# A change to a kernel

A Trainium2 kernel in raw Bass. Each change is traced through the code before it is run; then its result is given, and at the end why.

## The inputs

From the reference program:

~~~python
kernel_name = 'mk_seq_postln_d1_jaxref_r4_1a40e1'
_drawn_inputs = setup_inputs
def setup_inputs(seed: int=0):
    np.random.seed(seed)
    _w = jnp.asarray
    def _L0_attn_setup():
        import jax, jax.numpy as jnp
        import numpy as np
        import math
        B, N, E, D = (4, 2048, 256, 64)
        key = jax.random.key(seed)
        kx, kq, kk, kv, ko = jax.random.split(key, 5)
        x = jax.random.normal(kx, (B, N, E), dtype=jnp.float32)
        wq = jnp.sign(jax.random.normal(kq, (D, E), dtype=jnp.float32)) / math.sqrt(E)
        wk = jnp.sign(jax.random.normal(kk, (D, E), dtype=jnp.float32)) / math.sqrt(E)
        wv = jnp.sign(jax.random.normal(kv, (D, E), dtype=jnp.float32)) / math.sqrt(E)
        wo = jnp.sign(jax.random.normal(ko, (E, D), dtype=jnp.float32)) / math.sqrt(D)
        return {'x': x, 'wq': wq, 'wk': wk, 'wv': wv, 'wo': wo}
    _L0_attn_in = _L0_attn_setup()
    def _L0_ffn_setup():
        import jax, jax.numpy as jnp
        import numpy as np
        D_IN, D_HID = (256, 1024)
        def _ternary(key, shape):
            return jax.random.randint(key, shape, -1, 2).astype(jnp.float32)
        def _tlin(x, w, s):
            return jnp.einsum('bsi,oi->bso', x, w) * s
        key = jax.random.key(seed)
        ks = jax.random.split(key, 12)
        inv = lambda fan: 1.0 / np.sqrt(fan).astype(np.float32)
        return {'x': jax.random.normal(ks[0], (4, 512, D_IN), dtype=jnp.float32), 'w1_w': _ternary(ks[1], (D_HID, D_IN)), 'w1_s': jax.random.uniform(ks[2], (D_HID,), dtype=jnp.float32) * inv(D_IN), 'w2_w': _ternary(ks[3], (D_HID, D_IN)), 'w2_s': jax.random.uniform(ks[4], (D_HID,), dtype=jnp.float32) * inv(D_IN), 'h1_w': _ternary(ks[5], (D_HID, D_HID)), 'h1_s': jax.random.uniform(ks[6], (D_HID,), dtype=jnp.float32) * inv(D_HID), 'h2_w': _ternary(ks[7], (D_HID, D_HID)), 'h2_s': jax.random.uniform(ks[8], (D_HID,), dtype=jnp.float32) * inv(D_HID), 'w3_w': _ternary(ks[9], (D_IN, D_HID)), 'w3_s': jax.random.uniform(ks[10], (D_IN,), dtype=jnp.float32) * inv(D_HID)}
    _L0_ffn_in = _L0_ffn_setup()
    _d = {'L0_attn_x': _L0_attn_in['x'], 'L0_attn_wq': _L0_attn_in['wq'], 'L0_attn_wk': _L0_attn_in['wk'], 'L0_attn_wv': _L0_attn_in['wv'], 'L0_attn_wo': _L0_attn_in['wo'], 'L0_ffn_w1_w': _L0_ffn_in['w1_w'], 'L0_ffn_w1_s': _L0_ffn_in['w1_s'], 'L0_ffn_w2_w': _L0_ffn_in['w2_w'], 'L0_ffn_w2_s': _L0_ffn_in['w2_s'], 'L0_ffn_h1_w': _L0_ffn_in['h1_w'], 'L0_ffn_h1_s': _L0_ffn_in['h1_s'], 'L0_ffn_h2_w': _L0_ffn_in['h2_w'], 'L0_ffn_h2_s': _L0_ffn_in['h2_s'], 'L0_ffn_w3_w': _L0_ffn_in['w3_w'], 'L0_ffn_w3_s': _L0_ffn_in['w3_s']}
    _x0 = _d['L0_attn_x']
    _d['L0_attn_x'] = jax.random.normal(jax.random.fold_in(jax.random.key(seed), 1), (1, 4096, 256), dtype=_x0.dtype)
    del _x0
    return _d
def setup_inputs(seed=0):
    import zlib
    import numpy as np
    out = dict(_drawn_inputs(seed))
    spreads = {}
    factors = {'L0_ffn_w1_w': 8.0,
     'L0_ffn_w1_s': 8.0,
     'L0_ffn_w2_w': 8.0,
     'L0_ffn_w2_s': 8.0,
     'L0_ffn_h1_w': 8.0,
     'L0_ffn_h1_s': 8.0,
     'L0_ffn_h2_w': 8.0,
     'L0_ffn_h2_s': 8.0,
     'L0_ffn_w3_w': 8.0,
     'L0_ffn_w3_s': 8.0}
    for name, (base, spread) in spreads.items():
        noise = np.random.default_rng([zlib.crc32(name.encode()), seed]).standard_normal(out[name].shape)
        drawn = base * np.exp(spread * noise) if base else spread * noise
        out[name] = jnp.asarray(drawn.astype(out[name].dtype))
    for name, factor in factors.items():
        out[name] = (out[name] * factor).astype(out[name].dtype)
    return out
~~~

## The kernel

This version passes the check below. Parts that the changes do not touch are left out, as marked.

~~~python
import math
import concourse.bass as bass
from concourse import mybir
from contextlib import ExitStack
P = 128
TOK, E, D, HID = 4096, 256, 64, 1024
BLK = 512
NB = TOK // BLK
NP = NB // 2
TPB = BLK // P
EC = E // P
HC = HID // P
HALF = HID // 2
KH = HC // 2
# ... lines 15 to 18 left out
W1_AT, W2_AT = 0, EC * HID
NPROD = 7
USES = 18
SLOTS = 3
# ... lines 23 to 29 stand in the diff
    return sum(2 if kind == "sums" else 1 for kind, _ in BIT_ORDER[:upto])
WARM_START = 7
# ... lines 32 to 38 stand in the diff
def homes(p, l):
    a, b, c, d, e, f = quarters(p)
    return (a, b, c, d, e, f) if l == 0 else (f, e, b, a, c, d)
def slot_of(p, u):
# ... lines 43 to 49 left out
def build(nc, xT_in, xr_in, wkv_src, wq_in, wo_in, w1_in, w2_in, h1_in, h2_in, w3_src, sc_in, s3_in, out):
    f32, f32r, i32, u16 = mybir.dt.float32, mybir.dt.float32r, mybir.dt.int32, mybir.dt.uint16
    ALU, ACT, AX = mybir.AluOpType, mybir.ActivationFunctionType, mybir.AxisListType
    ctx = ExitStack()
    with ctx:
        def sem(name):
            return ctx.enter_context(nc.semaphore(name))
        width = {f32: 4, f32r: 4, i32: 4, mybir.dt.bfloat16: 2, mybir.dt.uint8: 1}
        first = -(-nc.sbuf_base // 32) * 32
        top = [first]
        def sb(name, shape, dt=f32):
            at = top[0]
            top[0] = at + -(-math.prod(shape[1:]) * width[dt] // 32) * 32
            assert top[0] <= nc.sbuf_usable_end
            return nc.alloc_sbuf_tensor_at(name, shape, dt, offset=at)
        def over(name, at, shape, dt=f32):
            return nc.alloc_sbuf_tensor_at(name, shape, dt, offset=at)
        w12 = sb("w12", [P, 2 * EC * HID], f32r)
        w3_at = top[0]
        w3 = sb("w3", [P, HC, E], f32r)
        ring = sb("ring", [P, SLOTS, KH, HALF], f32r)
        q_at = top[0]
        quarter = [sb(f"quarter{i}", [P, KH, BLK]) for i in range(6)]
        u_at = top[0]
# ... lines 74 to 83 stand in the diff
        junk = sb("junk", [P, 2 * WCH], mybir.dt.uint8)
        T1s = sb("T1s", [2 * D, 2, E], f32r)
        s3b = sb("s3b", [P, E])
        sc = sb("sc", [P, 4, HC])
# ... lines 88 to 97 left out
        lowf = sb("lowf", [P, 4, BITS])
        fsum = sb("fsum", [1, FLAGS])
        flag = sb("flag", [1, FLAGS], i32)
# ... lines 101 to 106 left out
        wq = over("wq", q_at + 2 * 8192, [P, EC, 2 * D])
        wqr = over("wqr", q_at + 2 * 8192 + 1024, [P, EC, 2 * D], f32r)
        xT = [over(f"xT{f}", r_at + 4096 * f, [P, TPB * E]) for f in range(NB)]
        xhi = [over(f"xhi{i}", x1T_at + 4096 * i, [P, EC, BLK], f32r) for i in range(4)]
# ... lines 111 to 117 stand in the diff
        ps = ctx.enter_context(nc.psum_tensor("ps", [P, 8, BLK], f32))
        A, B = 0, 4
        w12_dram = nc.dram_tensor("w12_dram", (P, 2 * EC * HID), f32, kind="Internal").ap()
        q_dram = nc.dram_tensor("q_dram", (P, NB - 4, BLK), f32, kind="Internal").ap()
        w3_dram = nc.dram_tensor("w3_dram", (P, HC * E), f32, kind="Internal").ap()
# ... lines 123 to 132 left out
        unit_in = [sem(f"unit_in{i}") for i in range(NU)]
        unit_out = [sem(f"unit_out{i}") for i in range(NU)]
# ... lines 135 to 137 left out
        combo_step, combos_made, bits_done = sem("combo_step"), sem("combos_made"), sem("bits_done")
        flagsum, fsum_done, flag_done = sem("flagsum"), sem("fsum_done"), sem("flag_done")
# ... lines 140 to 143 left out
        op_tile, op_ready, tr_ready = sem("op_tile"), sem("op_ready"), sem("tr_ready")
        trhi_done, trlo_done = sem("trhi_done"), sem("trlo_done")
        l1_tile, silu_done, h_made = sem("l1_tile"), sem("silu_done"), sem("h_made")
        t_done, hi_done, lo_done = sem("t_done"), sem("hi_done"), sem("lo_done")
        lo_tail, shift_half, shift_done = sem("lo_tail"), sem("shift_half"), sem("shift_done")
        prod, cp_done, add_done, gelu_done = sem("prod"), sem("cp_done"), sem("add_done"), sem("gelu_done")
# ... lines 150 to 176 left out
        def n_add(L, i, j):
            return 12 * L + 4 * i + j + 1
# ... lines 179 to 183 left out
        UNIT_STORED = 32
        def rows_bank(b):
            if b < NB - 2:
                return A + 2 * (b % 2)
            return B + 2 * (b % 2)
        def rows_of(b):
            at = rows_bank(b)
            return ps[:, at:at + 2, :].rearrange("p a n -> p (a n)").rearrange("p (t e) -> p t e", e=E)
        def tail_rows(q):
            return ps[:, (B + 2, B + 3, A, A + 1)[q], 0:E]
        def tiles_of(x):
            return x.rearrange("p (t c n) -> p c t n", c=EC, t=TPB)
# ... lines 196 to 203 stand in the diff
            sources = (h1_in, h2_in)
            def load_xT(f):
                sp.dma_start(xT[f][:, :], xT_in[:, f * TPB * E:(f + 1) * TPB * E]).then_inc(xT_here[f], 16)
            def store_q(b):
                sp.wait_ge(q_raw, b - 1)
                sp.dma_start(q_dram[:, b - 4, :], q_stage[b - 4][:, :]).then_inc(q_stored, 16)
            def load_q(b):
                sp.wait_ge(q_stored, 16 * (NB - 4))
                sp.dma_start(xr[:, b % 4, 0:BLK], q_dram[:, b - 4, :]).then_inc(xf_in[b % 4], 16)
            def load_rows(b):
                sp.dma_start(xr[:, b % 4, :], xr_in[:, b * TPB * E:(b + 1) * TPB * E]).then_inc(xf_in[b % 4], 16)
            def relay_w12(i):
                at = i * EC * HID
                sp.dma_start(w12_dram[:, at:at + EC * HID], (w1_in, w2_in)[i]).then_inc(w12_relayed[i], 16)
            def load_w12(i):
                at = i * EC * HID
                sp.wait_ge(w12_relayed[i], 16)
                sp.dma_start(w12[:, at:at + EC * HID].bitcast(f32), w12_dram[:, at:at + EC * HID]).then_inc(w12_in[i], 16)
            def relay_hidden(l):
                src = sources[l].rearrange("p (h i n) -> p h i n", h=2, i=KH)[:, :, :, 0:HALF]
                for h in range(2):
                    sp.dma_start(combos[:, l, 5 + h, :, :], src[:, h, :, :]).then_inc(hidden_relayed[l], 16)
            def load_unit(i):
                if i >= 6:
                    sp.wait_ge(l1_tile, 2 * HC * (i - 5))
                src = sources[i // KH].rearrange("p (h i n) -> p h i n", h=2, i=KH)[:, :, i % KH, :]
                sp.dma_start(unit[i][:, :, :].rearrange("p (h a) n -> p h (a n)", h=2), src).then_inc(unit_in[i], 16)
            def store_unit(i):
                sp.wait_ge(combos_made, i + 1)
                sp.dma_start(combos[:, i // KH, 0:4, i % KH, :], unit[i][:, :, :]).then_inc(unit_out[i], 16)
                sp.dma_start(combos[:, i // KH, 4, i % KH, :], beside[i][:, :]).then_inc(unit_out[i], 16)
            def load_ring(g):
                L, n = g // NPROD, g % NPROD
                if g >= SLOTS:
                    sp.wait_ge(prod, n_prod((g - SLOTS) // NPROD, (g - SLOTS) % NPROD, KH - 1))
                if L < 2 and n == 0:
                    sp.wait_ge(hidden_relayed[L], 32)
                if L < 2 and n == 2:
                    for i in range(L * KH, (L + 1) * KH):
                        sp.wait_ge(unit_out[i], UNIT_STORED)
                sp.dma_start(ring[:, g % SLOTS, :, :].bitcast(f32), combos[:, L % 2, combo_of[n], :, :]).then_inc(ring_in[g % SLOTS], 16)
            def store_block(b):
                if b == NB - 2:
                    sp.wait_ge(tail_norm, TPB)
                else:
                    sp.wait_ge(norm_done[1], b + 1)
                sp.dma_start(out[:, b * TPB * E:(b + 1) * TPB * E], xr[:, b % 4, :]).then_inc(stored[b % 2], 16)
            sp.dma_start(xT[0][:, 0:E], xT_in[:, 0:E]).then_inc(x_first, 16)
            sp.dma_start(xT[0][:, E:TPB * E], xT_in[:, E:TPB * E]).then_inc(xT_here[0], 16)
# ... lines 253 to 255 left out
            for dst, src in ((wo[:, :], wo_in), (sc[:, :, :], sc_in), (s3b[:, :], s3_in.partition_broadcast(P))):
                sp.dma_start(dst, src).then_inc(cst_in, 16)
# ... lines 258 to 284 left out
            sp.dma_start(w3_dram, w3_src).then_inc(w3_relayed, 16)
            for p in range(NP):
# ... lines 287 to 293 left out
                if p > 0:
                    store_block(2 * p - 1)
                    if p < NP - 1:
                        sp.wait_ge(stored[0], 16 * p)
                        load_q(2 * p + 2)
                load_ring(g + 5)
                if 0 < p < NP - 1:
                    sp.wait_ge(stored[1], 16 * p)
# ... lines 302 to 304 left out
                load_ring(g + 6)
                if p == 0:
                    store_unit(6)
# ... lines 308 to 313 stand in the diff
                        store_unit(7)
                    load_ring(g + n)
                    if p == 0 and n == 9:
                        sp.wait_ge(w3_relayed, 16)
                        sp.wait_ge(unit_out[5], UNIT_STORED)
                        sp.wait_ge(bits_done, n_bits("sums", 5))
                        sp.dma_start(w3[:, :, :].rearrange("p k e -> p (k e)").bitcast(f32), w3_dram).then_inc(w3_in, 16)
            store_block(NB - 2)
            for q in range(TPB):
                sp.wait_ge(*((tile_norm[1], q + 1) if q < TPB - 1 else (last_norm[1], 1)))
                at = (NB - 1) * TPB * E + q * E
                sp.dma_start(out[:, at:at + E], xr[:, 3, q * E:(q + 1) * E]).then_inc(stored[1], 16)
            sp.wait_ge(stored[0], NP * 16)
            sp.wait_ge(stored[1], (NP - 1 + TPB) * 16)
        @block.gpsimd
        def _(pool):
# ... lines 330 to 337 left out
            nc.gpsimd.memset(lowf[:, :, :], 0.0).then_inc(made, 1)
            pool.wait_ge(made, 7)
            def combine(i):
# ... lines 341 to 348 stand in the diff
                pool.wait_ge(combo_step, 3 * i + 1)
                nc.gpsimd.tensor_tensor(w21, w21, w22, ALU.add).then_inc(combo_step, 1)
                pool.wait_ge(combo_step, 3 * i + 2)
                nc.gpsimd.tensor_tensor(w11, w21, w11, ALU.subtract).then_inc(combo_step, 1)
                pool.wait_ge(combo_step, 3 * i + 3)
                nc.gpsimd.tensor_tensor(w12_, w12_, w11, ALU.subtract).then_inc(combos_made, 1)
# ... lines 355 to 384 left out
            def quarter_made(p, l, which, c):
                if l == 0:
                    pool.wait_ge(h_made, HC * (2 * p + which // 2) + KH * (which % 2) + c + 1)
                else:
                    pool.wait_ge(gelu_done, n_gelu(2 * p, (0, 1, 3, 2)[which], c))
            def differences(p, l):
                L = 2 * p + l
                x11, _, x12, x22, t2 = (quarter[i] for i in homes(p, l)[:5])
                for c in range(KH):
# ... lines 394 to 400 left out
                    elif p > 0:
                        pool.wait_ge(lo_done, n_split(p - 1, 16, c))
                    else:
                        pool.wait_ge(unit_out[0], UNIT_STORED)
                        pool.wait_ge(bits_done, n_bits("sums", 0))
# ... lines 406 to 416 left out
            combine(0)
            inverse_deviation_tilewise(0)
            combine(1)
            inverse_deviation(0, 1)
# ... lines 421 to 432 stand in the diff
                        combine(i)
                differences(p, 1)
                if p < NP - 1:
# ... lines 436 to 445 left out
        def _(act):
            taken = [0]
            def bits(src, s, col):
                if taken[0]:
                    act.wait_ge(bits_done, taken[0])
                taken[0] += 1
                n = math.prod(src.shape[1:])
                dst = junk[:, 0:n] if len(src.shape) == 2 else junk[:, 0:n].rearrange("p (a n) -> p a n", a=src.shape[1])
                nc.scalar.activation(dst, src, ACT.Copy, accum_out=lowf[:, s, col:col + 1]).then_inc(bits_done, 1)
            def bits_of_wq():
                bits(low_halves(wq[:, :, :].rearrange("p c n -> p (c n)")), 0, BITS - 1)
# ... lines 457 to 462 left out
                nc.scalar.copy(xhi[f % 4].rearrange("p c (t n) -> p c t n", t=TPB), tiles_of(xT[f])).then_inc(xhi_done, 1)
            def bits_of_w12(i):
                act.wait_ge(w12_in[i // EC], 16)
# ... lines 466 to 478 stand in the diff
            def raw_q(b):
                act.wait_ge(q_ready, b + 1)
                nc.scalar.copy(xr[:, b, 0:BLK] if b < 4 else q_stage[b - 4][:, :], ps[:, Q_BANK[b], :]).then_inc(q_raw, 1)
            def hi_of_q(b):
                if b < 2:
                    act.wait_ge(q_ready, b + 1)
                else:
# ... lines 486 to 493 stand in the diff
            def hi_of_transposed(b, bank):
                act.wait_ge(tr_ready, b + 1)
                if b in (2, 3):
                    act.wait_ge(unit_out[b + 4], UNIT_STORED)
                for c in range(EC):
                    nc.scalar.copy(x1T[b % 2][:, 0, c, :], ps[:, bank + c, :]).then_inc(trhi_done, 1)
# ... lines 500 to 503 left out
            def silu(beta, j, base):
                act.wait_ge(l1_tile, 2 * HC * beta + 2 * j + 1)
                if beta > 0 or j >= 2:
                    act.wait_ge(h_made, HC * beta + j - 1)
                if beta == 2 and j == 0:
                    act.wait_ge(unit_out[6], UNIT_STORED)
                    act.wait_ge(unit_out[7], UNIT_STORED)
                nc.scalar.activation(sg[:, j % 2, :], ps[:, base + (2 * j) % 4, :], ACT.Silu, scale=sc[:, 0, j:j + 1]).then_inc(silu_done, 1)
            def slot_free(p, u):
# ... lines 513 to 516 left out
                if p < 0:
                    if u == USES - 1:
                        act.wait_ge(unit_out[1], UNIT_STORED)
                        act.wait_ge(unit_out[2], UNIT_STORED)
                elif u < 2 * NPROD:
                    act.wait_ge(prod, n_prod(2 * p + u // NPROD, u % NPROD, KH - 1))
                elif u < 16:
                    act.wait_ge(w3a, p + 1)
                elif u == 16:
# ... lines 526 to 528 left out
            def hi(p, u, c):
# ... lines 530 to 532 left out
                elif n in (2, 3, 4, 5):
                    act.wait_ge(t_done, n_t(L, t_of(n, c)))
                elif u < NPROD:
                    beta, at = {0: (2 * p, 0), 1: (2 * p, KH), 6: (2 * p + 1, KH)}[n]
                    act.wait_ge(h_made, HC * beta + at + c + 1)
# ... lines 538 to 541 left out
            def copy_out(L, i, j):
# ... lines 543 to 545 left out
                elif L > 0:
                    act.wait_ge(gelu_done, n_gelu(L - 1, 3 if i == 0 else 2, j))
                if i == 0 and L == 0:
                    act.wait_ge(unit_out[3], UNIT_STORED)
                if i == 2 and L == 0:
                    act.wait_ge(unit_out[4], UNIT_STORED)
                    act.wait_ge(bits_done, n_bits("sums", 4))
                if i == 2 and L % 2 == 0 and L > 0:
                    act.wait_ge(sum_done[1], L)
                nc.scalar.copy(U[:, 1 if i == 2 else 0, j, :], ps[:, B + j, :]).then_inc(cp_done, 1)
            def gelu(p, l, i, j):
# ... lines 557 to 559 left out
                if i == 0:
                    act.wait_ge(add_done, n_add(L, 0, j))
# ... lines 562 to 564 left out
                    elif p > 0:
                        act.wait_ge(lo_done, n_split(p - 1, 17, j))
                    else:
                        for i in range(KH):
                            act.wait_ge(unit_out[i], UNIT_STORED)
                elif i == 1:
                    act.wait_ge(prod, n_prod(L, 4, j))
                    src, dst = ps[:, B + j, :], t2
                    act.wait_ge(lo_done, n_split(p, u0 + 2, j))
                    act.wait_ge(t_done, n_t(L, 15))
                elif i == 2:
                    act.wait_ge(add_done, n_add(L, 1, j))
                    src, dst = U[:, 1, j, :], x11
                    act.wait_ge(lo_done, n_split(p, u0 + 3, j))
                else:
                    act.wait_ge(add_done, n_add(L, 2, j))
# ... lines 581 to 583 left out
            def hidden(p, l):
                L, u0 = 2 * p + l, NPROD * l
                more = p < NP - 1
                for j in range(KH):
                    copy_out(L, 0, j)
# ... lines 589 to 610 stand in the diff
                            hi_of_q(2 * p + 2 + i)
                        else:
                            hi_of_transposed(2 * p + 2 + i, A + 2 * i)
                for j in range(KH):
# ... lines 615 to 622 stand in the diff
                for j in range(KH):
                    gelu(p, l, 2, j)
                    hi(p, u0 + 7, j)
                if l == 1 and not more:
                    for c in range(KH):
# ... lines 628 to 633 stand in the diff
                        hi(p, u0 + 8, j)
                    elif not more:
                        hi(p, u0 + 10, j)
            nc.scalar.dma_start(wkv[:, :, :], wkv_src).then_inc(wkv_in, 16)
            nc.scalar.dma_start(wq[:, :, :], wq_in).then_inc(wq_here, 16)
# ... lines 639 to 642 left out
            nc.scalar.copy(wqr[:, :, :], wq[:, :, :]).then_inc(wq_rounded, 1)
# ... lines 644 to 653 left out
            bits_of_whole(0)
# ... lines 655 to 657 left out
            nc.scalar.activation(T1s[:, 0, :], ps[:, 3, 0:E], ACT.Copy, scale=CTX_SCALE).then_inc(t1_hi, 1)
# ... lines 659 to 664 left out
            bits_of_whole(1)
# ... lines 666 to 669 left out
            for j in range(HC):
                silu(0, j, A)
                if j == 0:
                    bits_of_whole(2)
                if j == 2:
                    bits_of_sums(0)
# ... lines 676 to 679 left out
                if j == 6:
                    bits_of_whole(3)
            for j in range(HC):
                silu(1, j, A)
                if j == 0:
# ... lines 685 to 695 stand in the diff
                if p < NP - 1:
                    beta = 2 * p + 2
                    for j in range(HC):
                        silu(beta, j, B)
                        hi(p, 15 + j // KH, j % KH)
                    for j in range(HC):
                        silu(beta + 1, j, B)
# ... lines 703 to 713 left out
        def _(dve):
            def flag_out(s):
                dve.wait_ge(flagsum, s + 1)
                nc.vector.tensor_reduce(fsum[:, s:s + 1], flag_at(s), AX.X, ALU.max).then_inc(fsum_done, 1)
                dve.wait_ge(fsum_done, s + 1)
                nc.vector.tensor_scalar(flag[:, s:s + 1], fsum[:, s:s + 1], 0.0, None, ALU.is_gt).then_inc(flag_done, 1)
            def lo_of_q(b):
                lower = slice(D, 2 * D)
                raw = ps[lower, Q_BANK[b], :] if b < 2 else xr[lower, b % 4, 0:BLK]
# ... lines 723 to 729 left out
            def lo_of_transposed(b, bank):
                for c in range(EC):
                    dve.wait_ge(trhi_done, b * EC + (c + 1))
                    nc.vector.tensor_tensor(x1T[b % 2][:, 1, c, :], ps[:, bank + c, :], x1T[b % 2][:, 0, c, :].bitcast(f32),
                                            ALU.subtract).then_inc(trlo_done, 1)
            def residual1(b, bank):
                dve.wait_ge(op_ready, b)
                dve.wait_ge(xf_in[b % 4], xf_rows(b))
                nc.vector.tensor_tensor(xr[:, b % 4, :], ps[:, bank:bank + 2, :].rearrange("p a n -> p (a n)"),
# ... lines 739 to 749 left out
            def stats(ln, b, n, tiles=range(TPB)):
# ... lines 751 to 754 left out
                elif b == 2:
# ... lines 756 to 773 left out
            def gate(p, beta, j, base):
                x11, x21, x12, x22 = homes(p, 0)[:4]
                dst = ((x11, x21), (x12, x22))[beta % 2][j // KH]
                dve.wait_ge(silu_done, HC * beta + j + 1)
                dve.wait_ge(l1_tile, 2 * HC * beta + 2 * j + 2)
                nc.vector.scalar_tensor_tensor(quarter[dst][:, j % KH, :], ps[:, base + (2 * j + 1) % 4, :], sc[:, 1, j:j + 1],
                                               sg[:, j % 2, :], ALU.mult, ALU.mult).then_inc(h_made, 1)
# ... lines 781 to 785 left out
            def add_first(L, j):
                dve.wait_ge(cp_done, n_copy(L, 0, j))
                dve.wait_ge(prod, n_prod(L, 1, j))
                nc.vector.tensor_tensor(U[:, 0, j, :], ps[:, A + j, :], U[:, 0, j, :], ALU.add).then_inc(add_done, 1)
            def add_fourth(L, j):
                dve.wait_ge(cp_done, n_copy(L, 2, j))
                dve.wait_ge(prod, n_prod(L, 5, j))
                nc.vector.tensor_tensor(U[:, 1, j, :], ps[:, A + j, :], U[:, 1, j, :], ALU.add).then_inc(add_done, 1)
            def add_third(L, j):
                dve.wait_ge(cp_done, n_copy(L, 1, j))
                dve.wait_ge(prod, n_prod(L, 6, j))
                nc.vector.tensor_tensor(U[:, 0, j, :], ps[:, A + j, :], U[:, 0, j, :], ALU.add).then_inc(add_done, 1)
            def hidden(p, l):
                L, u0 = 2 * p + l, NPROD * l
                more = p < NP - 1
                a, b = 2 * p + 2, 2 * p + 3
                if l == 0 and p > 0:
                    residual2(2 * p - 1)
# ... lines 804 to 809 stand in the diff
                    if j > 0:
                        lo(p, u0 + 3, j - 1)
                if l == 0 and p > 0:
# ... lines 813 to 821 left out
                if more:
                    for i in range(2):
                        if l == 0:
                            lo_of_q(a + i)
                        else:
                            lo_of_transposed(a + i, A + 2 * i)
                for j in range(KH):
                    lo(p, u0 + 6, j)
                for j in range(KH + 1):
                    if j < KH:
                        add_fourth(L, j)
                    if L == 0 and j == 1:
                        residual1(a, B)
                    if L == 0 and j == KH - 1:
                        residual1(b, B + 2)
                    if j > 0:
                        lo(p, u0 + 7, j - 1)
                if l == 0 and p > 0 and more:
# ... lines 840 to 848 stand in the diff
                if l == 1 and not more:
                    residual2(NB - 2)
                for j in range(KH + 1):
# ... lines 852 to 863 left out
            for f in range(NB):
# ... lines 865 to 867 left out
                nc.vector.tensor_copy(kv[f % 2][:, :], ps[:, f % 2, :]).then_inc(kv_out, 1)
                if f < NB - 1:
                    low_x(f)
                if f == 0:
                    flag_out(0)
# ... lines 873 to 875 left out
            nc.vector.tensor_copy(ET[:, :, :], ps[0:D, 2, 0:D].unsqueeze(1).broadcast_to([D, 2, D])).then_inc(et_out, 1)
# ... lines 877 to 879 left out
            nc.vector.scalar_tensor_tensor(T1s[:, 1, :], ps[:, 3, 0:E], CTX_SCALE, T1s[:, 0, :].bitcast(f32),
# ... lines 881 to 893 left out
            def attention_residual(q, y):
                dve.wait_ge(op_tile, q + 1)
                return nc.vector.tensor_tensor(y, ps[:, q, 0:E], y, ALU.add)
# ... lines 897 to 903 left out
            flag_out(1)
# ... lines 905 to 907 left out
            for j in range(HC):
                gate(0, 0, j, A)
# ... lines 910 to 917 left out
            for j in range(HC):
                if j == KH:
                    dve.wait_ge(q_stored, 16 * (NB - 4))
                gate(0, 1, j, A)
                if j == 0:
                    lo(0, 0, KH - 1)
                elif j <= KH:
                    lo(0, 1, j - 1)
                if j == 5:
                    flag_out(2)
            for p in range(NP):
                hidden(p, 0)
                hidden(p, 1)
                if p < NP - 1:
                    beta = 2 * p + 2
                    for j in range(HC):
                        gate(p + 1, beta, j, B)
# ... lines 935 to 938 left out
                    for j in range(HC):
                        gate(p + 1, beta + 1, j, B)
# ... lines 941 to 948 left out
        def _(pe):
            def q_pieces(pieces, view):
                for n in pieces:
# ... lines 952 to 959 left out
                    last = nc.tensor.matmul(ps[:, Q_BANK[b], :], wqr[:, c, :] if view is exact else wq[:, c, :], view(x),
# ... lines 961 to 963 left out
            def kv_products(f):
# ... lines 965 to 971 left out
                for q in range(TPB):
                    if f == 0 and q == 1:
                        pe.wait_ge(xT_here[0], 16)
                    for c in range(EC):
                        last = nc.tensor.matmul(ps[:, f % 2, q * P:(q + 1) * P], xt[:, q, c, :], wkv[:, c, :],
                                                start=c == 0, stop=c == EC - 1)
                last.then_inc(kv_ready, 1)
            def energy(f):
                pe.wait_ge(kv_out, f + 1)
                for q in range(TPB):
                    k, v = kv[f % 2][:, q * P:q * P + D], kv[f % 2][:, q * P + D:(q + 1) * P]
                    last = nc.tensor.matmul(ps[0:D, 2, 0:D], v, k, start=(f == 0 and q == 0),
                                            stop=(f == NB - 1 and q == TPB - 1))
                last.then_inc(et_ready, 1)
            def keep_clock(n, bank):
                for _ in range(n):
                    nc.tensor.matmul(ps[:, bank, :], zeros[:, 0:P], zeros[:, :], start=True, stop=True)
# ... lines 989 to 994 left out
            def attention_out(b, to):
# ... lines 996 to 998 left out
                last.then_inc(op_ready, 1)
            def transposed_tile(b, q, bank):
                y = xr[:, b % 4, :].rearrange("p (t e) -> p t e", e=E)
                for c in range(EC):
                    last = nc.tensor.transpose(ps[:, bank + c, q * P:(q + 1) * P], y[:, q, c * P:(c + 1) * P], ident[:, :])
                return last
            def transposes(b, bank):
                pe.wait_ge(norm_done[0], b)
                for q in range(TPB):
# ... lines 1008 to 1018 stand in the diff
            inexact = [None] * FLAGS
            def load_flag(s):
                pe.wait_ge(flag_done, s + 1)
# ... lines 1022 to 1026 left out
            def stages_from(s, stages):
                if s == len(stages):
                    return
                load_flag(s)
                with pe.If(inexact[s] == 0):
                    stages[s](exact)
                    stages_from(s + 1, stages)
                with pe.Else():
                    for n in range(s, len(stages)):
                        pe.wait_ge(flag_done, n + 1)
                        stages[n](plain)
            def l1_free(beta, t):
                p = beta // 2
                if t >= 4:
                    u = t - 4
                    pe.wait_ge(silu_done if u % 2 == 0 else h_made, HC * beta + u // 2 + 1)
                elif beta % 2 == 1:
                    pe.wait_ge(silu_done if t % 2 == 0 else h_made, HC * (beta - 1) + HC - 1 + t // 2)
                elif beta > 0:
                    pe.wait_ge(gelu_done, n_gelu(2 * p - 1, 1, t))
                elif t == 3:
                    pe.wait_ge(q_raw, NB - 2)
            def l1(beta, base, view, side=None):
                for t in range(2 * HC):
                    j, at = t // 2, (W1_AT, W2_AT)[t % 2]
# ... lines 1052 to 1054 left out
                    for n in range(2 * EC):
# ... lines 1056 to 1058 left out
                        w = view(w12[:, at + c * HID + j * P:at + c * HID + (j + 1) * P])
                        last = nc.tensor.matmul(ps[:, base + t % 4, :], w, view(x1T[beta % 2][:, part, c, :]),
# ... lines 1061 to 1064 left out
            def bank_free(p, l, n, j):
                L = 2 * p + l
                if n == 0 and l == 0:
# ... lines 1068 to 1070 left out
                    elif j == 0:
                        pe.wait_ge(h_made, 2 * HC * (p + 1))
                elif n == 0:
# ... lines 1074 to 1076 left out
                elif n == 1 and l == 0:
                    if j == 0:
                        if p == 0:
                            pe.wait_ge(h_made, 2 * HC)
                        else:
                            pe.wait_ge(w3_used, 2 * p)
                elif n == 1:
                    pe.wait_ge(add_done, n_add(L - 1, 2, j))
                elif n in (2, 3, 4):
                    pe.wait_ge(cp_done, n_copy(L, n - 2, j))
                elif n == 5:
                    pe.wait_ge(add_done, n_add(L, 0, j))
                    if p < NP - 1 and l == 1 and j == 0:
                        pe.wait_ge(trlo_done, EC * (2 * p + 4))
                else:
                    pe.wait_ge(add_done, n_add(L, 1, j))
            def product(p, l, n, view):
                L, u = 2 * p + l, NPROD * l + n
# ... lines 1095 to 1103 stand in the diff
                    for k in range(KH):
                        if j == 0:
                            pe.wait_ge(lo_done, n_split(p, u, k))
                        w = view(ring[:, g % SLOTS, k, j * P:(j + 1) * P])
                        for part in range(2):
                            last = nc.tensor.matmul(ps[:, bank + j, :], w, view(R[slot_of(p, u)][:, part, k, :]),
                                                    start=n in (0, 1, 5) and k == 0 and part == 0,
# ... lines 1111 to 1121 stand in the diff
                        transposes(a + i, A + 2 * i)
                product(p, l, 4, view)
                product(p, l, 5, view)
                if l == 0 and more:
                    for i in range(2):
                        pe.wait_ge(gelu_done, n_gelu(L, 1, 2 * i + 1))
# ... lines 1128 to 1134 stand in the diff
                product(p, l, 6, view)
            def w3_half(b, half, view):
                p, u = b // 2, 14 + 2 * (b % 2) + half
                at = {14: 0, 15: KH, 16: KH, 17: 0}[u]
                first = u in (14, 16)
                slot = R[slot_of(p, u)]
                if first and b < NB - 2:
                    for j in range(2 * (b % 2), 2 * (b % 2) + 2):
                        pe.wait_ge(add_done, n_add(2 * p + 1, 2, j))
                elif first:
                    for j in range(2 * (b % 2), 2 * (b % 2) + 2):
                        pe.wait_ge(gelu_done, n_gelu(2 * p + 1, 1, j))
                for k in range(KH):
                    pe.wait_ge(lo_done, n_split(p, u, k))
                    w = view(w3[:, at + k, :])
# ... lines 1150 to 1160 left out
            def w3_last(view):
                p, L = NP - 1, 2 * NP - 1
                def tile(u, q):
                    first = u == 16
                    slot, at = R[slot_of(p, u)], KH if first else 0
                    if first:
                        pe.wait_ge(*((gelu_done, n_gelu(L, 1, 2 + q)) if q < 2 else (add_done, n_add(L, 2, q - 2))))
                    for k in range(KH):
                        if q == 0:
                            pe.wait_ge(*((lo_tail, k + 1) if first else (lo_done, n_split(p, 16, k))))
                        for part in range(2):
                            last = nc.tensor.matmul(tail_rows(q), view(slot[:, part, k, q * P:(q + 1) * P]), view(w3[:, at + k, :]),
# ... lines 1173 to 1183 left out
            flag_sum(0)
            kv_products(1)
            energy(0)
            def front(view):
# ... lines 1188 to 1198 left out
                pe.wait_ge(fsum_done, 1)
                nc.tensor.matmul(ps[:, 3, 0:E], ET[:, :, :].rearrange("p a d -> p (a d)"), wo[:, :],
# ... lines 1201 to 1203 left out
                for q in range(TPB):
                    attention_tile(0, q, ps[:, q, 0:E]).then_inc(op_tile, 1)
# ... lines 1206 to 1212 left out
                flag_sum(1)
# ... lines 1214 to 1216 left out
                attention_half(1).then_inc(op_ready, 1)
# ... lines 1218 to 1220 left out
            def attention_half(h):
                pe.wait_ge(qlo_done, 2)
                pe.wait_ge(q_raw, 4 + h)
                for q in (2 * h, 2 * h + 1):
                    last = attention_tile(1, q, ps[:, 4 + h, q % 2 * E:(q % 2 + 1) * E])
                return last
            def first_l1(view):
# ... lines 1228 to 1231 left out
                def flag_side(t):
                    if t == HC + 4:
                        pe.wait_ge(trlo_done, 2 * EC)
# ... lines 1235 to 1241 stand in the diff
                    if p > 0:
                        hidden(p, 0, view)
                        hidden(p, 1, view)
                    if p < NP - 1:
                        l1(2 * p + 2, B, view)
# ... lines 1247 to 1249 left out
                        l1(2 * p + 3, B, view)
# ... lines 1251 to 1253 left out
            with pe.If(inexact[FLAGS - 1] == 0):
# ... lines 1255 to 1257 left out
def kernel(**inputs):
# ... lines 1259 to 1264 left out
    arrays = {
# ... lines 1266 to 1272 left out
        "h1T": get("ffn_h1_w").T.reshape(HC, P, HID).transpose(1, 0, 2).reshape(P, HC * HID),
        "h2T": get("ffn_h2_w").T.reshape(HC, P, HID).transpose(1, 0, 2).reshape(P, HC * HID),
        "w3T": get("ffn_w3_w").T.reshape(HC, P, E).transpose(1, 0, 2).reshape(P, HC * E),
        "scales": np.stack([get("ffn_" + n).reshape(HC, P) for n in ("w1_s", "w2_s", "h1_s", "h2_s")]).transpose(2, 0, 1),
# ... lines 1277 to 1285 left out
~~~

## The check

Each version is built for the chip and then run in the instruction-level simulator with its race detector on. The run must end, and the outputs must be finite and agree with the reference within bounds. A version can fail by a data race, a semaphore race, a deadlock, NaN or inf, wrong values, a read of memory that it has not written, or a refusal by the build. The simulator fills memory that was never written with NaN and refuses most reads of bytes that still belong to an earlier tile.

## Change 1, to the kernel above

~~~diff
--- before.py
+++ after.py
@@ -23,7 +23,7 @@
 NU = 2 * KH
 BITS = 3 * KH
 BIT_ORDER = [("wq", 0), ("whole", 0), *[("w12", i) for i in range(4)], ("whole", 1), ("whole", 2), ("sums", 0), ("whole", 3),
-             ("sums", 1), ("sums", 2), ("sums", 3), ("whole", 4), ("whole", 5), ("sums", 4),
+             ("sums", 1), ("whole", 4), ("sums", 2), ("sums", 3), ("whole", 5), ("sums", 4),
              ("whole", 6), ("whole", 7), ("sums", 5), ("sums", 6), ("sums", 7), ("w3", 0), ("w3", 1)]
 def n_bits(what, i):
     upto = BIT_ORDER.index((what, i)) + 1
@@ -32,7 +32,7 @@
 TR1_AFTER = 4
 ACT_TILES = (2, 3)
 Q_BETWEEN = 4
-FLAGS = 5
+FLAGS = 7
 Q_BANK = (4, 5, 6, 7, 5, 4, 5, 3)
 def quarters(p):
     return (0, 1, 2, 3, 4, 5) if p % 2 == 0 else (1, 0, 3, 2, 5, 4)
@@ -74,10 +74,10 @@
         U = sb("U", [P, 2, KH, BLK])
         r_at = top[0]
         R = [sb(f"R{i}", [P, 2, KH, BLK], f32r) for i in range(SLOTS)]
+        xr_at = top[0]
         xr = sb("xr", [P, 4, TPB * E])
         x1T_at = top[0]
         x1T = [sb(f"x1T{i}", [P, 2, EC, BLK], f32r) for i in range(2)]
-        qs_at = top[0]
         qs = [sb(f"qs{i}", [P, BLK], f32r) for i in range(2)]
         sg_at = top[0]
         sg = sb("sg", [P, 2, BLK])
@@ -111,7 +111,8 @@
         xlo = [over(f"xlo{f}", r_at + 4096 * f, [P, TPB * E], f32r) for f in range(NB)]
         t2_at, c11_at = q_at + 4 * 8192, q_at + 5 * 8192
         unit_at = (t2_at, r_at + 2 * 16384, r_at + 2 * 16384 + 8192, u_at, u_at + 8192, w3_at, x1T_at, x1T_at + 8192)
-        beside_at = (c11_at, c11_at + 2048, c11_at + 4096, c11_at + 6144, qs_at, qs_at + 2048, sg_at + 2048, sg_at)
+        rows_at = [xr_at + 4096 * b + 2048 for b in (2, 3)]
+        beside_at = (c11_at, c11_at + 2048, c11_at + 4096, c11_at + 6144, *rows_at, sg_at + 2048, sg_at)
         unit = [over(f"unit{i}", unit_at[i], [P, 4, HALF]) for i in range(NU)]
         beside = [over(f"beside{i}", beside_at[i], [P, HALF]) for i in range(NU)]
         scaled = U[:, 1, 2:4, :].rearrange("p a n -> p (a n)").rearrange("p (t e) -> p t e", e=E)
@@ -196,8 +197,8 @@
         def low_halves(ap):
             return ap.bitcast(u16).rearrange("p (n two) -> p n two", two=2)[:, :, 0]
         def flag_at(s):
-            bank = (A + 3, A, B + 3, B + 3, B)[s]
-            return ps[0:1, bank, 0:(1, BITS, BITS, BITS, 4 * BITS)[s]]
+            bank = (A + 3, A, B + 3, A + 3, B + 3, A + 3, B)[s]
+            return ps[0:1, bank, 0:(1, 4, KH, 2 * KH, KH, 2 * KH, 4 * BITS)[s]]
         block = ctx.enter_context(nc.Block())
         @block.sync
         def _(sp):
@@ -308,6 +309,9 @@
                 if p < NP - 1:
                     for b in (2 * p + 2, 2 * p + 3):
                         sp.wait_ge(qlo_done, b + 1)
+                        if p == 0:
+                            sp.wait_ge(unit_out[b + 2], UNIT_STORED)
+                            sp.wait_ge(bits_done, n_bits("sums", b + 2))
                         load_rows(b)
                 for n in range(7, 14 if p == NP - 1 else 17):
                     if p == 0 and n == 8:
@@ -341,8 +345,6 @@
                 w11, w21, w12_, w22 = (unit[i][:, a, :] for a in range(4))
                 pool.wait_ge(unit_in[i], 16)
                 pool.wait_ge(bits_done, n_bits("whole", i))
-                if i in (4, 5):
-                    pool.wait_ge(op_ready, 1)
                 if i >= 6:
                     pool.wait_ge(h_made, 2 * HC)
                 nc.gpsimd.tensor_tensor(beside[i][:, :], w11, w21, ALU.subtract).then_inc(combo_step, 1)
@@ -421,12 +423,11 @@
             pool.wait_ge(norm_done[0], 1)
             combine(2)
             combine(3)
+            combine(4)
             for p in range(NP):
                 differences(p, 0)
                 if p > 0:
                     inverse_deviation(1, 2 * p)
-                else:
-                    combine(KH)
                 further_differences(p, 0)
                 if p == 0:
                     for i in range(KH + 1, NU):
@@ -466,13 +467,13 @@
                 bits(low_halves(w12[:, i * WCH:(i + 1) * WCH]), 0, i)
             def bits_of_whole(i):
                 act.wait_ge(unit_in[i], 16)
-                bits(unit[i][:, 0:3:2, :].bitcast(u16).rearrange("p a (n two) -> p a n two", two=2)[:, :, :, 0], 1 + i // KH, 3 * (i % KH))
+                bits(unit[i][:, 0:3:2, :].bitcast(u16).rearrange("p a (n two) -> p a n two", two=2)[:, :, :, 0], 1 + i // KH, i % KH)
             def bits_of_sums(i, parts=range(2)):
                 act.wait_ge(combos_made, i + 1)
                 if 0 in parts:
-                    bits(low_halves(unit[i][:, :, :].rearrange("p a n -> p (a n)")), 1 + i // KH, 3 * (i % KH) + 1)
+                    bits(low_halves(unit[i][:, :, :].rearrange("p a n -> p (a n)")), 1 + i // KH, KH + 2 * (i % KH))
                 if 1 in parts:
-                    bits(low_halves(beside[i][:, :]), 1 + i // KH, 3 * (i % KH) + 2)
+                    bits(low_halves(beside[i][:, :]), 1 + i // KH, KH + 2 * (i % KH) + 1)
             def bits_of_w3(h):
                 act.wait_ge(w3_in, 16)
                 bits(low_halves(w3[:, h * KH:(h + 1) * KH, :].rearrange("p k e -> p (k e)")), 3, h)
@@ -486,8 +487,6 @@
                     act.wait_ge(op_ready, max(b - 2, 1))
                 if b in (2, 3):
                     act.wait_ge(q_raw, b - 1)
-                    act.wait_ge(unit_out[b + 2], UNIT_STORED)
-                    act.wait_ge(bits_done, n_bits("sums", b + 2))
                 elif b >= 4:
                     act.wait_ge(xf_in[b % 4], Q_HERE)
                 nc.scalar.copy(qs[b % 2][:, :], ps[:, Q_BANK[b], :] if b < 2 else xr[:, b % 4, 0:BLK]).then_inc(qhi_done, 1)
@@ -589,22 +588,23 @@
                     hi(p, u0 + 2, j)
                 if L == 0:
                     bits_of_whole(5)
+                if L == 1:
+                    bits_of_sums(7)
                 for j in range(KH):
                     gelu(p, l, 0, j)
                     hi(p, u0 + 3, j)
-                if L == 0:
-                    bits_of_sums(4)
-                    bits_of_whole(6)
                 for j in range(KH):
                     copy_out(L, 1, j)
                     hi(p, u0 + 4, j)
+                    if L == 0 and 1 <= j <= 2:
+                        bits_of_sums(4, range(j - 1, j))
                 if L == 0:
-                    bits_of_whole(7)
+                    bits_of_whole(6)
                 for j in range(KH):
                     copy_out(L, 2, j)
                     hi(p, u0 + 5, j)
                 if L == 0:
-                    bits_of_sums(5)
+                    bits_of_whole(7)
                 if more:
                     for i in range(2):
                         if l == 0:
@@ -615,8 +615,7 @@
                     gelu(p, l, 1, j)
                     hi(p, u0 + 6, j)
                 if L == 0:
-                    bits_of_sums(6)
-                    bits_of_sums(7)
+                    bits_of_sums(5)
                 if L == 1:
                     for h in range(2):
                         bits_of_w3(h)
@@ -628,6 +627,8 @@
                         hi(p, u0 + 8, c)
                     for c in range(KH):
                         hi(p, u0 + 9, c)
+                if L == 0:
+                    bits_of_sums(6)
                 for j in range(KH):
                     gelu(p, l, 3, j)
                     if l == 0:
@@ -685,11 +686,11 @@
                     bits_of_sums(1)
                 if j < KH:
                     hi(0, 1, j)
-                if j == 3:
+                if j == 1:
+                    bits_of_whole(4)
+                if j == 4:
                     bits_of_sums(2)
-                if j == 5:
-                    bits_of_sums(3)
-            bits_of_whole(4)
+            bits_of_sums(3)
             for p in range(NP):
                 hidden(p, 0)
                 hidden(p, 1)
@@ -804,6 +805,10 @@
                     stats(1, 2 * p - 1, 2 * p)
                 for j in range(KH):
                     lo(p, u0 + 2, j)
+                    if L == 0 and j == 1:
+                        flag_out(3)
+                    if L == 1 and j == KH - 1:
+                        flag_out(5)
                 for j in range(KH + 1):
                     if j < KH:
                         add_first(L, j)
@@ -840,9 +845,9 @@
                     residual1(a, B)
                     residual1(b, B + 2)
                 if L == 0:
-                    flag_out(3)
+                    flag_out(4)
                 if p == 0 and l == 1:
-                    flag_out(4)
+                    flag_out(6)
                 if l == 1 and not more:
                     for c in range(KH):
                         lo(p, u0 + 8, c)
@@ -1008,11 +1013,11 @@
                     last = transposed_tile(b, q, bank)
                 last.then_inc(tr_ready, 1)
             def flag_sum(s):
-                pe.wait_ge(bits_done, (n_bits("wq", 0), n_bits("w12", 3), n_bits("sums", KH - 1), n_bits("sums", NU - 1), n_bits("w3", 1))[s])
-                if s == 0:
-                    at = lowf[:, 0, BITS - 1:BITS]
-                elif s < FLAGS - 1:
-                    at = lowf[:, s - 1, :]
+                pe.wait_ge(bits_done, n_bits(*(("wq", 0), ("w12", 3), ("whole", KH - 1), ("sums", KH - 1), ("whole", NU - 1),
+                                               ("sums", NU - 1), ("w3", 1))[s]))
+                if s < FLAGS - 1:
+                    row, col, n = ((0, BITS - 1, 1), (0, 0, 4), (1, 0, KH), (1, KH, 2 * KH), (2, 0, KH), (2, KH, 2 * KH))[s]
+                    at = lowf[:, row, col:col + n]
                 else:
                     at = lowf[:, :, :].rearrange("p s c -> p (s c)")
                 nc.tensor.matmul(flag_at(s), ones[:, :], at, start=True, stop=True).then_inc(flagsum, 1)
@@ -1095,9 +1100,17 @@
                 g = NPROD * L + n
                 bank = B if n in (0, 2, 3, 4) else A
                 for j in range(KH):
+                    if L == 0 and n == 0 and j == KH - 1:
+                        pe.wait_ge(h_made, 2 * HC)
+                        flag_sum(3)
                     if L == 0 and n == 6 and j == KH - 1:
                         pe.wait_ge(sum_done[0], 3)
-                        flag_sum(3)
+                        flag_sum(4)
+                    if L == 1 and n == 1 and j == 0:
+                        pe.wait_ge(add_done, n_add(0, 2, KH - 1))
+                        flag_sum(5)
+                    if L < 2 and n == 1 and j == KH - 1:
+                        pe.wait_ge(fsum_done, 4 + 2 * L)
                     bank_free(p, l, n, j)
                     if j == 0:
                         pe.wait_ge(ring_in[g % SLOTS], 16 * (g // SLOTS + 1))
@@ -1111,11 +1124,17 @@
                                                     stop=n in (1, 4, 6) and k == KH - 1 and part == 1, skip_group_check=True)
                     last.then_inc(prod, 1)
             def hidden(p, l, view):
+                without_sums(p, l, view)
+                with_sums(p, l, view)
+            def without_sums(p, l, view):
+                product(p, l, 0, view)
+                product(p, l, 1, view)
+            def with_sums(p, l, view):
                 L = 2 * p + l
                 more = p < NP - 1
                 a, b = 2 * p + 2, 2 * p + 3
-                for n in range(4):
-                    product(p, l, n, view)
+                product(p, l, 2, view)
+                product(p, l, 3, view)
                 if more and l == 1:
                     for i in range(2):
                         pe.wait_ge(add_done, n_add(L, 0, 2 * i + 1))
@@ -1128,7 +1147,7 @@
                         attention_out(a + i, lambda q, at=B + 2 * i: ps[:, at + q // 2, q % 2 * E:(q % 2 + 1) * E])
                 if p == 0 and l == 1:
                     pe.wait_ge(gelu_done, n_gelu(L, 1, 0))
-                    flag_sum(4)
+                    flag_sum(6)
                 if not more and l == 1:
                     w3_half(NB - 2, 0, view)
                     w3_half(NB - 2, 1, view)
@@ -1235,7 +1254,8 @@
                         flag_sum(2)
                 l1(0, A, view, side)
                 l1(1, A, view, flag_side)
-            stages_from(0, (front, first_l1, lambda view: hidden(0, 0, view), lambda view: hidden(0, 1, view)))
+            stages_from(0, (front, first_l1, lambda view: without_sums(0, 0, view), lambda view: with_sums(0, 0, view),
+                            lambda view: without_sums(0, 1, view), lambda view: with_sums(0, 1, view)))
             load_flag(FLAGS - 1)
             def rest(view):
                 for p in range(NP):
~~~

### Trace

1. The hunks, in order.
- `BIT_ORDER`: ("whole", 4) moves ahead of ("sums", 2).
- `FLAGS` 5 to 7: sizes of `fsum`, `flag`, `inexact`.
- `xr_at` added, `qs_at` removed; `beside[4]`, `beside[5]` move from `qs` into `xr` slots 2 and 3.
- `flag_at`: seven banks and widths.
- SP: `load_rows(2)`, `load_rows(3)` gain waits on `unit_out[4/5]` and the sums bits.
- Pool: `op_ready` wait dropped; `combine(4)` moves before `differences(0, 0)`.
- ACT: new `lowf` columns; `hi_of_q` loses two waits; bit counts move.
- DVE: `flag_out(3)` and `flag_out(5)` added, the later ones renumbered.
- PE: `flag_sum` reindexed, two new flag matmuls, `hidden` split in two, six stages.

2. Does ACT issue the counts in `BIT_ORDER`? `n_bits` relies on it. silu(0): whole 2, sums 0, whole 3. silu(1): sums 1, whole 4 at j=1, sums 2 at j=4, then sums 3. hidden(0,0): whole 5, sums 4 (`range(0,1)` at j=1, `range(1,2)` at j=2), whole 6, whole 7, sums 5, sums 6. hidden(0,1): sums 7, then w3. This is the list exactly, with two increments per sums.

3. Columns. KH=4 and BITS=12. Whole takes `i % KH`, 0..3; sums takes 4+2k and 5+2k, 4..11. Row 0 holds w12 in 0..3 and wq in 11; row 3 holds w3. `flag_sum` slices have n = 1, 4, 4, 8, 4, 8, equal to the `flag_at` widths; the last is 48. Unused columns are zeroed by `memset(lowf)`.

4. Is each stage covered by its flag? Products 0 and 1 load the relayed copies `[..., 0:HALF]`, that is (h0, first) and (h1, first), which are `unit[:, 0:3:2]`. Flags 2 and 4 cover them. Products 2 to 6 need flags 3 and 5, which `load_flag` demands before `with_sums`. The coverage holds in both If and Else.

5. New bytes of `beside[4]`. `xr` has 4 slots of 4096 bytes; `rows_at` is `xr_at + 8192 + 2048` and `xr_at + 12288 + 2048`, 2048 bytes each. `raw_q` writes `xr[:, b, 0:BLK]`, the lower 2048 bytes, and `hi_of_q` and `lo_of_q` read only those. The overlapping writer is `load_rows(2/3)`, which now waits for `unit_out[b + 2]` at 32 (both store DMAs) and for the sums bits. `xr_at` did not exist before, so no printed overlay used it. Whether a left-out line names `qs_at` is not visible.

6. The dropped `op_ready` wait protected `qs` while the attention of blocks 0 and 1 read it. `combine(4)` no longer touches `qs`. The waits removed from `hi_of_q` guarded `beside` in `qs`; its remaining `op_ready` wait still protects `qs` from the earlier attention.

7. Can `load_rows` now deadlock? Row 3 needs sums 5, which ACT issues after the `gelu(0,0,1)` loop. That loop needs product 4, whose ring loads SP issues before `load_rows` (`load_ring(g + 5)`, `load_ring(g + 6)` precede). Sums 5 needs combine(5), which Pool reaches after `further_differences(0, 0)` with whole 5 already counted. `store_unit(4)` and `store_unit(5)` must precede `load_rows` on SP or the old `hi_of_q` wait, which gates `qlo_done`, would have hung. No ring g=7 load is needed before sums 5. No cycle appears.

8. `combine(4)` ahead of `differences(0, 0)`: it waits for whole 4, at silu(1) j=1. ACT up to there needs `h_made`, `unit_in[4]` and combine(1), not `t_done`. `combo_step` still runs 3·i in order, 0..7. The issue place of `load_unit(4)` is left out, but its helper adds no wait for i=4.

9. ACT self-hazard: does `copy_out(0, 0, 0)` overwrite U[:,0], home of unit 3, while sums 3 still reads? Whole 4 used to follow and drain it. Now part 1 of sums 3 begins with `act.wait_ge(bits_done, taken[0])`, so part 0, the reader of unit 3, is complete. Part 1 reads `beside[3]` in quarter 5; whole 5 waits for it before gelu 0 writes there. For unit 4, `copy_out` with i=2 waits for sums 4 explicitly. Sums 7 waits out sums 6, and its own part 0, before `hi_of_transposed` writes x1T. Its part 1 in `sg` is drained by the w3 counts before silu(2).

10. flag_sum(2) now runs earlier, on whole 3. Bank 7 is free: `attention_half(1)` waited `q_raw` 5, covering block 3's raw read, and `trlo_done` 2·EC covers transposes. Product 0 at j=3 writes bank 7 only after `load_flag(2)`, which implies `fsum_done` 3.

11. flag_sum(3), bank 3, in product(0,0,0) at j=3. `h_made` ≥ 16 means every gate has read the l1 banks. Sums 3 precedes ACT's hidden. DVE reaches `flag_out(3)` after `lo(0, 2, 1)`, needing hi(0,2,1), which follows `copy_out` j=0,1; those products are already issued. Bank 3 is next written by product 1 at j=3, behind `fsum_done` 4. The Trainium skill's PSUM page says `first_mm` clears bits for the whole 2 KiB bank; product 1 at j=3 starts afresh afterwards, so no open sum is lost.

12. flag_sum(4), bank 7, in product 6 at j=3 keeps the `sum_done[0]` 3 wait; whole 7 was counted before `hi_of_q`. `flag_out(4)` stays between add_fourth and add_third; of DVE's work, product 6 j=0..2 needs only lo u=6 and add_fourth, both earlier on DVE. Product(0,1,0) follows `load_flag(4)`.

13. flag_sum(5), bank 3, in product(0,1,1) at j=0. `n_add(0, 2, 3)` = 12 is add_third's last read of bank 3. Sums 7 needs ACT past copy_out(1,0,3) and hi(9): products (1,0) are issued, t comes from Pool after combine(7). `flag_out(5)` follows lo(0,9,3), needing no product 1. Product 1 at j=3 waits `fsum_done` 6. That closes the ring of waits without a cycle.

14. `flag_out` order on DVE is 3, 4, 5, 6, as the `flagsum` increments. `load_flag(FLAGS - 1)` ahead of `rest` loads flag 6. `fsum` grows from 20 to 28 bytes, inside its 32-byte padding.

15. Weighing. The riskiest new access is `beside[4]`/`beside[5]` inside `xr`, closed by `sp.wait_ge(unit_out[b + 2], UNIT_STORED)` with the sums wait before `load_rows(b)`. Bank 3's reuse is closed by `pe.wait_ge(fsum_done, 4 + 2 * L)`. No fault was found in the printed lines; the residue is left-out code. The forecast is a pass.

Verdict before the run: it passes the check (chance of passing: 82 in 100).

### Result

The version passed the check.

## Why change 1 passed

A near version deadlocked:

~~~text
DeadlockException: Deadlock detected!
simulate(): machine quiescent with 12 timeline(s) still parked — deadlock:
  Core 0: ACT waits for an instruction of its own.
  The program has branches, so an instruction said to be still to come may never run.
  Core 0: ACT is stuck at I-1275 (TensorCopy, kernel.py:492): bits_done (Sem152) is 23 and must be >= 25. ACT I-1306 (Activation, kernel.py:453) would add 1, but comes 18 instructions after this wait, on the same engine; 7 more instructions would add to it.
[cut]
~~~

From that version to this one:

~~~diff
--- before.py
+++ after.py
@@ -75,8 +75,8 @@
         r_at = top[0]
         R = [sb(f"R{i}", [P, 2, KH, BLK], f32r) for i in range(SLOTS)]
+        xr_at = top[0]
         xr = sb("xr", [P, 4, TPB * E])
         x1T_at = top[0]
         x1T = [sb(f"x1T{i}", [P, 2, EC, BLK], f32r) for i in range(2)]
-        qs_at = top[0]
         qs = [sb(f"qs{i}", [P, BLK], f32r) for i in range(2)]
         sg_at = top[0]
@@ -112,5 +112,6 @@
         t2_at, c11_at = q_at + 4 * 8192, q_at + 5 * 8192
         unit_at = (t2_at, r_at + 2 * 16384, r_at + 2 * 16384 + 8192, u_at, u_at + 8192, w3_at, x1T_at, x1T_at + 8192)
-        beside_at = (c11_at, c11_at + 2048, c11_at + 4096, c11_at + 6144, qs_at, qs_at + 2048, sg_at + 2048, sg_at)
+        rows_at = [xr_at + 4096 * b + 2048 for b in (2, 3)]
+        beside_at = (c11_at, c11_at + 2048, c11_at + 4096, c11_at + 6144, *rows_at, sg_at + 2048, sg_at)
         unit = [over(f"unit{i}", unit_at[i], [P, 4, HALF]) for i in range(NU)]
         beside = [over(f"beside{i}", beside_at[i], [P, HALF]) for i in range(NU)]
@@ -309,4 +310,7 @@
                     for b in (2 * p + 2, 2 * p + 3):
                         sp.wait_ge(qlo_done, b + 1)
+                        if p == 0:
+                            sp.wait_ge(unit_out[b + 2], UNIT_STORED)
+                            sp.wait_ge(bits_done, n_bits("sums", b + 2))
                         load_rows(b)
                 for n in range(7, 14 if p == NP - 1 else 17):
@@ -342,6 +346,4 @@
                 pool.wait_ge(unit_in[i], 16)
                 pool.wait_ge(bits_done, n_bits("whole", i))
-                if i in (4, 5):
-                    pool.wait_ge(op_ready, 1)
                 if i >= 6:
                     pool.wait_ge(h_made, 2 * HC)
@@ -486,6 +488,4 @@
                 if b in (2, 3):
                     act.wait_ge(q_raw, b - 1)
-                    act.wait_ge(unit_out[b + 2], UNIT_STORED)
-                    act.wait_ge(bits_done, n_bits("sums", b + 2))
                 elif b >= 4:
                     act.wait_ge(xf_in[b % 4], Q_HERE)
~~~

The change moves `bits_of_sums(5)` on ACT from before the `hi_of_q` loop to after the loop of `gelu(p, l, 1, j)`. That is the delicate place. Counting `BIT_ORDER` as printed, `n_bits("whole", 7)` is 23 and `n_bits("sums", 5)` is 25.

In the near version `beside[5]` still lay in `qs`, so `hi_of_q(3)` kept `act.wait_ge(bits_done, n_bits("sums", b + 2))`. Its message fits exactly: a TensorCopy on ACT needs 25, sees 23, and the increments come later on the same engine. The 7 further increments are the second of sums 5, two each of sums 6 and 7, and two of w3. The engine waits for its own later instruction.

Here `rows_at` puts `beside[4]` and `beside[5]` in the upper 2048 bytes of `xr` slots 2 and 3. `hi_of_q` writes only `qs` and reads `0:BLK`, so it needs no such wait. The overwriting access is now `load_rows(b)`, and SP carries `sp.wait_ge(bits_done, n_bits("sums", b + 2))` with the `unit_out` wait. ACT reaches sums 5 without row 3: at `L == 0`, `residual1(b, B + 2)` is met only in the `add_fourth` loop, while sums 5 comes before `gelu(p, l, 2, j)`. The rule comes from the code and the message.

The trace in hindsight. The forecast was right. Steps 6 and 7 decide it: the waits leave `hi_of_q`, and SP's wait on sums 5 closes no cycle. Recounted: 23 and 25 for whole 7 and sums 5, `n_add(0, 2, 3)` = 12, `fsum` 20 to 28 bytes. Step 4 rests on the left-out `combo_of`, though the waits in `load_ring` at n = 0 and n = 2 agree with it. Step 7 infers where `store_unit(4)` and `store_unit(5)` stand, and steps 5 and 8 note unseen lines. The pass settles these for the simulator: no hang and no reported race on the moved `beside` bytes or the reused flag banks. Behaviour on a chip: not run.

To carry over. When work that raises a semaphore is moved later on an in-order engine, check that no wait for its count stands earlier on that same engine; if a buffer moves so that the wait moves to another queue, check that the producer does not need that queue's next step.
